# A change to a kernel

A Trainium2 kernel in raw Bass. Each change is traced through the code before it is run; then its result is given, and at the end why.

## The inputs

From the reference program:

~~~python
kernel_name = 'mk_seq_preln_d1_jaxref_r8_8eafc3'
~~~

The reference program's inputs, by name, type and shape:

~~~text
L0_attn_x: float32 [8, 512, 128]
L0_attn_in_proj_w: float32 [256, 128]
L0_attn_conv_w: float32 [128, 8]
L0_attn_conv_b: float32 [128]
L0_attn_x_proj_w: float32 [40, 128]
L0_attn_dt_proj_w: float32 [128, 8]
L0_attn_dt_proj_b: float32 [128]
L0_attn_A_log: float32 [128, 16]
L0_attn_D_param: float32 [128]
L0_attn_out_proj_w: float32 [128, 128]
L0_attn_ln1_g: float32 [128]
L0_attn_ln1_b: float32 [128]
L0_attn_ln2_g: float32 [128]
L0_attn_ln2_b: float32 [128]
L0_attn_w1: float32 [512, 128]
L0_attn_b1: float32 [512]
L0_attn_w2: float32 [128, 512]
L0_attn_b2: float32 [128]
L0_ffn_router_w: float32 [128, 8]
L0_ffn_w1: float32 [8, 128, 256]
L0_ffn_w2: float32 [8, 256, 128]
~~~

## The kernel

This version passes the check below. Parts that the changes do not touch are left out, as marked.

~~~python
import concourse.bass as bass
from concourse import mybir
from contextlib import ExitStack
FP32 = mybir.dt.float32
FP32R = mybir.dt.float32r
BF16 = mybir.dt.bfloat16
ALU = mybir.AluOpType
ACT = mybir.ActivationFunctionType
AX = mybir.AxisListType
NB, T, D = 8, 512, 128
P = 128
NT = T // P
NS = 16
KC = 8
HF = 4
NE, FE = 8, 2
EPS_LN, EPS_TOP = 1e-5, 1e-9
BCP = 96
V_CONVB, V_DTB, V_D, V_G1, V_B1, V_G2, V_B2, V_FB, V_ALOG = 0, 1, 2, 3, 4, 5, 6, 7, 11
NV = V_ALOG + NS
R_DBX, R_H, R_HC = 2, 4, 8
FIRST_ROUND, FULL_FROM, FULL_TO, ROUNDS = -2, 4, NB - 2, NB + 3
NORMS, FRONT, SCAN, MIDDLE, EXPERT, TAIL = range(6)
def stages(i):
    out = []
    for b in (i + 2, i + 1, i, i - 1, i - 2, i - 3):
        if isinstance(b, int) and not 0 <= b < NB:
            b = None
        out.append(b)
    return out
def rounds(engine, body):
    for i in range(FIRST_ROUND, FULL_FROM):
        body(i)
    with engine.Fori(FULL_FROM, FULL_TO) as i:
        body(i)
    for i in range(FULL_TO, ROUNDS):
        body(i)
def mamba_moe(nc, x, vecs, in_wT, conv_rows, xbc_wT, xdt_w, dt_wT, out_wT, w1T, w2T, b2, router_w,
              moe_w1, moe_w2, identity, select, tie_limit, out):
    ctx = ExitStack()
    with ctx:
        def sb(name, shape, dt=FP32):
            return ctx.enter_context(nc.sbuf_tensor(name, shape, dt))
        def sem(name):
            return ctx.enter_context(nc.semaphore(name))
        vec = sb("vec", [P, NV])
        inw = sb("inw", [P, 2 * D])
        convw = [sb(f"convw{k}", [P, KC, D], FP32R) for k in range(2)]
        zw = [sb(f"zw{k}", [P, D], FP32R) for k in range(2)]
# ... lines 50 to 60 left out
        m2w = sb("m2w", [P, NE, FE, D])
        ident = sb("ident", [P, P])
        sel = sb("sel", [BCP, 2 * NS], BF16)
        tie = sb("tie", [P, NE * NE])
        expA = sb("expA", [P, NS])
        negA = sb("negA", [P, NS])
        neghalf = sb("neghalf", [P, NT])
        xs = sb("xs", [P, NB * T])
        xa = sb("xa", [P, 4 * T])
        xc = sb("xc", [P, 2 * T])
        zs = sb("zs", [P, 2 * T])
        delta = sb("delta", [P, 2 * T])
        u = sb("u", [P, 2 * T])
        bc = sb("bc", [BCP, 2 * T], BF16)
        cw = sb("cw", [P, NB * NT * NE])
        stat = [sb(f"stat{k}", [P, NT, 6]) for k in range(4)]
        mv = [sb(f"mv{k}", [P, NT, 2]) for k in range(4)]
        vare = [sb(f"vare{k}", [P, NT]) for k in range(4)]
        rstd = [sb(f"rstd{k}", [P, NT]) for k in range(4)]
        xn1 = sb("xn1", [P, T])
        xnT = [sb(f"xnT{k}", [P, KC - 1 + T], FP32R) for k in range(2)]
        resid = sb("resid", [BCP, T])
        midp = sb("midp", [BCP, T], BF16)
        reld = sb("reld", [P, T])
        expd = sb("expd", [P, T])
        lnd = sb("lnd", [P, T])
# ... lines 87 to 93 left out
        x1 = sb("x1", [P, T])
        xn2 = sb("xn2", [P, T])
# ... lines 96 to 111 left out
        convf = hm[:, 0:KC * D // T, :].rearrange("p a (k e) -> p (a k) e", e=D)
        m1w = hid[:, :, :].rearrange("p k (e f) -> p (k e) f", f=FE * P)
        def bank(name):
            return ctx.enter_context(nc.psum_tensor(name, [P, T], FP32))
# ... lines 116 to 118 left out
        pO = bank("pO")
        w_loaded, x0_loaded, xr_loaded, wb_loaded = sem("w_loaded"), sem("x0_loaded"), sem("xr_loaded"), sem("wb_loaded")
        consts_set, expA_done, negA_done, convw_done = sem("consts_set"), sem("expA_done"), sem("negA_done"), sem("convw_done")
        deltaw_mm, deltaw_done = sem("deltaw_mm"), sem("deltaw_done")
        stats_done = [sem(f"stats_done{k}") for k in range(4)]
        mv_done = [sem(f"mv_done{k}") for k in range(4)]
        vare_done = [sem(f"vare_done{k}") for k in range(4)]
        rstd_done = [sem(f"rstd_done{k}") for k in range(4)]
        norm_done = [sem(f"norm_done{k}") for k in range(4)]
        t1_mm, xnfull_done, xnhi_done, xnlo_done, conv_mm, xc_done = (
            sem("t1_mm"), sem("xnfull_done"), sem("xnhi_done"), sem("xnlo_done"), sem("conv_mm"), sem("xc_done"))
        convf_done, zw_split = sem("convf_done"), sem("zw_split")
        z_mm, zs_done, bc_mm, bchi_done = sem("z_mm"), sem("zs_done"), sem("bc_mm"), sem("bchi_done")
        resid_done, midp_done, bc_done = sem("resid_done"), sem("midp_done"), sem("bc_done")
        delta_mm, delta_read, expd_done, lnd_done = sem("delta_mm"), sem("delta_read"), sem("expd_done"), sem("lnd_done")
# ... lines 134 to 139 left out
        yg_done, out_mm, x1_done, xb_done, xx_done = sem("yg_done"), sem("out_mm"), sem("x1_done"), sem("xb_done"), sem("xx_done")
        t2_mm, x2T_done, hid_mm, hid_done, ffn_mm, res_done = (
            sem("t2_mm"), sem("x2T_done"), sem("hid_mm"), sem("hid_done"), sem("ffn_mm"), sem("res_done"))
        t3_mm, x3hi_done, x3T_done = sem("t3_mm"), sem("x3hi_done"), sem("x3T_done")
# ... lines 144 to 150 left out
        def of(t, b, n=T):
            places = t.shape[1] // n
            return t[:, bass.ds((b if places == NB else b % places) * n, n)]
        def tok(ap, j):
            return ap[:, j * D:(j + 1) * D]
        def apart(engine):
            engine.sem_inc(parted[engine.engine], 1)
        def B_bank(n):
            return pBC[2 * n % 3 if n < NS - 1 else 2]
        def C_bank(n):
            return pBC[(2 * n + 1) % 3 if n != NS - 2 else 0]
        def state_at(st, m):
            return (st[SCAN], m) if m < NS else (st[FRONT], m - NS)
        def slot_in(st, busy, idle):
            return busy if st[SCAN] is not None else idle
        FRONT_LOADS = 9
        BACK_LOADS = 7
# ... lines 168 to 172 left out
        def _(sp):
            sp.dma_start(xs4[:, 0], xv[:, 0]).then_inc(x0_loaded, 16)
            sp.dma_start(vec[:, :], vecs).then_inc(w_loaded, 16)
            sp.dma_start(ident[:, :], identity).then_inc(w_loaded, 16)
            sp.dma_start(inw[:, :], in_wT).then_inc(w_loaded, 16)
            sp.dma_start(convb, conv_rows.unsqueeze(0).broadcast_to([P, KC, D])).then_inc(w_loaded, 16)
            sp.dma_start(xbcw[:, :], xbc_wT).then_inc(w_loaded, 16)
            sp.dma_start(xdtw[:, :], xdt_w).then_inc(w_loaded, 16)
            sp.dma_start(dtw[:, :], dt_wT).then_inc(w_loaded, 16)
            sp.dma_start(sel[:, :], select).then_inc(w_loaded, 16)
            sp.dma_start(tie[:, :], tie_limit).then_inc(w_loaded, 16)
            sp.dma_start(xs4[:, 1:NB], xv[:, 1:NB]).then_inc(xr_loaded, 16)
            sp.dma_start(outw[:, :], out_wT).then_inc(wb_loaded, 16)
            sp.dma_start(f1w[:, :], w1T).then_inc(wb_loaded, 16)
            sp.dma_start(f2w[:, :, :], w2T).then_inc(wb_loaded, 16)
            sp.dma_start(b2all[:, :], b2.broadcast_to([P, D])).then_inc(wb_loaded, 16)
            sp.dma_start(rw[:, :], router_w).then_inc(wb_loaded, 16)
            sp.dma_start(m1w, moe_w1).then_inc(wb_loaded, 16)
            sp.dma_start(m2w[:, :, :, :], moe_w2).then_inc(wb_loaded, 16)
            with sp.Fori(0, NB) as b:
                sp.wait_ge(acc_done, b * NE + NE)
                sp.dma_start(ov[:, bass.ds(b, 1)], xs4[:, bass.ds(b, 1)]).then_inc(stored, 16)
            sp.wait_ge(stored, 16 * NB)
        HIDDEN_AT = [2, 4, 6, 8, 10, 12, 14, 16]
        SILU_AT = [3, 5, 7, 9, 11, 13, 15, 17]
        OUT_AT = [5, 7, 9, 11, 13, 15, 17, 19]
        WEIGH_AT = [6, 8, 10, 12, 14, 16, 18, 20]
        CONV_AT = (14, 14, 14, 15, 15, 16, 16, 16)
        FFN_AT = (12, 12, 13, 13)
        BANK = dict(t1=0, conv=0, bc=0, delta=0, z=0, h3=0, t3=1, router=1, out=1, t2=1, h0=1, h1=1, h2=1, ffn=1)
        def z_bank(st):
            return slot_in(st, BANK["z"], 1 - BANK["z"])
        def experts_at(slots, n, st):
            for e, slot in enumerate(slots):
                if slot < NS and slot == n and st[EXPERT] is not None:
                    yield st[EXPERT], e
                if slot >= NS and slot - NS == n and st[TAIL] is not None:
                    yield st[TAIL], e
        @block.tensor
        def _(pe):
# ... lines 213 to 220 left out
            def bank_of(st, k):
                return z_bank(st) if turns[k][0] == "z" else turns[k][3]
            def wait_bank(i, k):
                for back in range(1, 2 * len(turns)):
                    j = k - back
                    r = i if j >= 0 else i - 1
                    if isinstance(r, int) and r < FIRST_ROUND:
                        return
                    _, _, stage, _, read, per, nth = turns[j % len(turns)]
                    b = stages(r)[stage]
                    if bank_of(stages(r), j % len(turns)) == bank_of(stages(i), k) and b is not None:
                        pe.wait_ge(read, b * per + nth)
                        return
            def transpose4(dst, src, done):
                for j in range(NT):
                    last = nc.tensor.transpose(tok(dst, j), tok(src, j), ident[:, :])
                last.then_inc(done, 1)
# ... lines 238 to 301 left out
            def broadcast(row, bank, b, done):
                nc.tensor.matmul(bank[:, :], sel[:, row:row + 1].broadcast_to([BCP, P]), of(bc, b), start=True, stop=True).then_inc(done, 1)
            def broadcast_B(b, n):
                later = not isinstance(b, int) or b >= 1
# ... lines 306 to 317 left out
            def broadcast_C(b, n):
                if n == 0:
                    if not isinstance(b, int) or b >= 1:
                        pe.wait_ge(cs_done, b * NS)
                elif n == NS - 2:
                    pe.wait_ge(cs_done, b * NS + n)
                else:
                    pe.wait_ge(dBx_done, b * NS + n)
                broadcast(NS + n, C_bank(n), b, C_mm)
            def expert_hidden(b, e):
                if e == 0:
                    pe.wait_ge(x3T_done, b + 1)
                    if isinstance(b, int) and b == 0:
                        pe.wait_ge(m1w_split, 2)
                for f in range(FE):
                    if not isinstance(b, int) or b * NE + e >= 1:
                        pe.wait_ge(silu_done, b * NE * FE + e * FE + f - 1)
                    for k, (w, a) in enumerate(((0, 0), (1, 0), (0, 1))):
                        last = nc.tensor.matmul(pH[f][:, :], m1wp[w][:, e, f * P:(f + 1) * P], x3T[a][:, :],
                                                start=(k == 0), stop=(k == 2))
                    last.then_inc(ehid_mm, 1)
            def expert_out(b, e):
                pe.wait_ge(silu_done, b * NE * FE + e * FE + 2)
                if not isinstance(b, int) or b * NE + e >= 1:
                    pe.wait_ge(ym_done, b * NE + e)
                for j in range(NT):
                    for f in range(FE):
                        last = nc.tensor.matmul(tok(pO, j), hm[:, (e % 2) * FE + f, j * P:(j + 1) * P], m2w[:, e, f, :],
                                                start=(f == 0), stop=(f == FE - 1))
                last.then_inc(eout_mm, 1)
            def experts(st, n):
                for b, e in experts_at(HIDDEN_AT, n, st):
                    expert_hidden(b, e)
                for b, e in experts_at(OUT_AT, n, st):
                    expert_out(b, e)
            def body(i):
                st = stages(i)
                if isinstance(i, int) and i == 1:
                    pe.wait_ge(wb_loaded, 16 * BACK_LOADS)
                for n in range(NS):
                    b, m = state_at(st, n + 1)
                    if b is not None:
                        broadcast_C(b, m)
                    b, m = state_at(st, n + 2)
                    if b is not None:
                        broadcast_B(b, m)
                    if st[SCAN] is None and n == 2:
                        experts(st, n)
                    for k, (name, slots, stage, *_) in enumerate(turns):
                        for part, slot in enumerate(slots):
                            b = st[stage] if slot < NS else st[stage + 1]
                            if slot % NS == n and b is not None:
                                if part == 0:
                                    wait_bank(i, k)
                                product(st, name, b, part)
                    if not (st[SCAN] is None and n == 2):
                        experts(st, n)
            rounds(pe, body)
        @block.scalar
        def _(act):
            act.wait_ge(w_loaded, 16 * FRONT_LOADS)
            nc.scalar.activation(expA[:, :], vec[:, V_ALOG:V_ALOG + NS], ACT.Exp).then_inc(expA_done, 1)
            act.wait_ge(deltaw_mm, 1)
            nc.scalar.activation(deltaw[:, :], pG[0][:, 0:D], ACT.Copy).then_inc(deltaw_done, 1)
            DECAYS_AFTER = {13: (16, 17, 18)}
            def decays_before(i):
                if isinstance(i, int) and i == NB - 2:
                    return {4: (12, 13), 5: (14, 15), 14: (19, 20, 21), 15: (22, 23)}
                if isinstance(i, int) and i == NB - 1:
                    return {4: (8, 9, 10), 5: (11, 12), 10: (13, 14, 15)}
                return {4: (12, 13), 5: (14, 15), 14: (19, 20, 21, 22, 23), 15: (24, 25, 26, 27)}
            def decay(b, n):
                if n == 0:
                    act.wait_ge(delta_done, b + 1)
                    if isinstance(b, int) and b == 0:
                        act.wait_ge(negA_done, 1)
                if not isinstance(b, int) or b >= 1:
                    act.wait_ge(scan_done, (b - 1) * NS + n + 1)
                apart(act)
                nc.scalar.activation(dA[:, n, :], of(delta, b), ACT.Exp,
                                     scale=negA[:, n:n + 1]).then_inc(dA_done, 1)
            def body(i):
                st = stages(i)
                norms, front, middle, expert = st[NORMS], st[FRONT], st[MIDDLE], st[EXPERT]
                for n in range(NS):
                    b, m = state_at(st, n + 1)
                    if b is not None:
                        act.wait_ge(C_mm, b * NS + m + 1)
                        if not isinstance(b, int) or NS * b + m >= R_H:
                            act.wait_ge(hC_done, b * NS + m - R_H + 1)
                        nc.scalar.activation(cs[:, m % R_H, :], C_bank(m)[:, :], ACT.Copy).then_inc(cs_done, 1)
                    if norms is not None and n == 12:
                        act.wait_ge(t1_mm, norms + 1)
                        nc.scalar.activation(xn1[:, :], pG[BANK["t1"]][:, :], ACT.Identity,
                                             scale=vec[:, V_G1:V_G1 + 1], bias=vec[:, V_B1:V_B1 + 1]).then_inc(xnfull_done, 1)
                        if isinstance(norms, int) and norms == 0:
                            act.wait_ge(consts_set, 1)
                        else:
                            act.wait_ge(z_mm, norms)
                            act.wait_ge(conv_mm, norms)
                        act.wait_ge(xnfull_done, norms + 1)
                        nc.scalar.activation(xnT[0][:, KC - 1:], xn1[:, :], ACT.Copy).then_inc(xnhi_done, 1)
                    if expert is not None and n == 1:
                        act.wait_ge(t3_mm, expert + 1)
                        if not isinstance(expert, int) or expert >= 1:
                            act.wait_ge(ehid_mm, expert * NE * FE)
                        nc.scalar.activation(x3T[0][:, :], pG[BANK["t3"]][:, :], ACT.Copy).then_inc(x3hi_done, 1)
                    if front is not None and n == 2:
# ... lines 426 to 432 left out
                        nc.scalar.activation(of(xc, front), pG[BANK["conv"]][:, :], ACT.Silu,
                                             bias=vec[:, V_CONVB:V_CONVB + 1]).then_inc(xc_done, 1)
                    if front is not None and n == slot_in(st, 6, 8):
                        act.wait_ge(z_mm, front + 1)
# ... lines 437 to 444 left out
                    if front is not None and n == 3:
                        bias = vec[:, V_DTB:V_DTB + 1]
                        act.wait_ge(delta_mm, front + 1)
                        nc.scalar.activation(expd[:, :], pG[BANK["delta"]][:, :], ACT.Abs, bias=bias)
                        nc.scalar.activation(reld[:, :], pG[BANK["delta"]][:, :], ACT.Relu, bias=bias).then_inc(delta_read, 1)
                    if middle is not None and n == 6:
                        act.wait_ge(t2_mm, middle + 1)
                        nc.scalar.activation(x2T[:, :], pG[BANK["t2"]][:, :], ACT.Identity, scale=vec[:, V_G2:V_G2 + 1],
                                             bias=vec[:, V_B2:V_B2 + 1]).then_inc(x2T_done, 1)
                    if front is not None and n == 4:
                        act.wait_ge(delta_read, front + 1)
                        nc.scalar.activation(expd[:, :], expd[:, :], ACT.Exp, scale=-1.0).then_inc(expd_done, 1)
                    if front is not None and n == slot_in(st, 8, 4):
                        act.wait_ge(expd_done, front + 1)
                        nc.scalar.activation(lnd[:, :], expd[:, :], ACT.Ln, bias=1.0).then_inc(lnd_done, 1)
                    if expert is not None and n == 5:
                        act.wait_ge(rlog_done, expert + 1)
                        nc.scalar.activation(rexp[:, :, :], rlog[:, :, :], ACT.Exp).then_inc(rexp_done, 1)
                    for m in decays_before(i).get(n, ()):
                        b, m = state_at(st, m)
                        if b is not None:
                            decay(b, m)
                    for b, e in experts_at(SILU_AT, n, st):
                        for f in range(FE):
                            act.wait_ge(ehid_mm, b * NE * FE + e * FE + f + 1)
# ... lines 470 to 472 left out
                    if middle is not None and 7 <= n < 7 + HF:
# ... lines 474 to 477 left out
                        nc.scalar.activation(hid[:, k, :], pG[BANK[f"h{k}"]][:, :], ACT.Relu,
                                             bias=vec[:, V_FB + k:V_FB + k + 1]).then_inc(hid_done, 1)
                    if front is not None and n == 10:
                        act.wait_ge(resid_done, front + 1)
                        nc.scalar.activation(midp[64:96, :], resid[64:96, :], ACT.Copy).then_inc(midp_done, 1)
                        apart(act)
                        nc.scalar.activation(bc[32:64, bass.ds(front % 2 * T, T)], resid[32:64, :], ACT.Copy).then_inc(bc_done, 1)
                    for m in DECAYS_AFTER.get(n, ()):
                        b, m = state_at(st, m)
                        if b is not None:
                            decay(b, m)
            rounds(act, body)
        @block.vector
        def _(dve):
            for part in xnT:
                nc.vector.memset(part[:, 0:KC - 1].bitcast(FP32), 0.0)
            nc.vector.memset(neghalf[:, :], -0.5).then_inc(consts_set, 1)
            def split(parts, whole, done):
                nc.vector.tensor_copy(parts[0], whole).then_inc(done, 1)
                dve.wait_ge(done, 1)
                nc.vector.tensor_tensor(parts[1], whole, parts[0].bitcast(FP32), ALU.subtract).then_inc(done, 1)
            def statistics(k, b, src):
                apart(dve)
                for j in range(NT):
                    last = nc.vector.bn_stats(stat[k][:, j, :], tok(src, j))
                last.then_inc(stats_done[k], 1)
            def gather(k, b):
                dve.wait_ge(stats_done[k], b + 1)
                apart(dve)
                for j in range(NT):
                    last = nc.vector.bn_aggr(mv[k][:, j, :], stat[k][:, j, :])
                last.then_inc(mv_done[k], 1)
            def normalise(k, b, dst, src):
                dve.wait_ge(rstd_done[k], b + 1)
                apart(dve)
                for j in range(NT):
                    last = nc.vector.tensor_scalar(tok(dst, j), tok(src, j), mv[k][:, j, 0:1], rstd[k][:, j:j + 1],
                                                   ALU.subtract, ALU.mult)
                last.then_inc(norm_done[k], 1)
            def drive(b, n):
                if n == 0:
                    dve.wait_ge(u_done, b + 1)
                dve.wait_ge(B_mm, b * NS + n + 1)
                if not isinstance(b, int) or NS * b + n >= R_DBX:
                    dve.wait_ge(scan_done, b * NS + n - R_DBX + 1)
                nc.vector.tensor_tensor(dBx[:, n % R_DBX, :], of(u, b), B_bank(n)[:, :], ALU.mult).then_inc(dBx_done, 1)
            SUM_AT = (7, 11, 13)
            def sum_pairs(b, q):
                a = 4 * q % R_HC
                dve.wait_ge(hC_done, b * NS + 4 * q + 4)
                if not isinstance(b, int) or 4 * b + q >= 1:
                    dve.wait_ge(ysum_done, 4 * b + q)
                nc.vector.tensor_tensor(quad[:, :, :], hC[:, a:a + 2, :], hC[:, a + 2:a + 4, :], ALU.add).then_inc(quad_done, 1)
            def sum_quad(b, q):
                dve.wait_ge(quad_done, 4 * b + q + 1)
                nc.vector.tensor_tensor(quad[:, 0, :], quad[:, 0, :], quad[:, 1, :], ALU.add).then_inc(quarter_done, 1)
            def sum_total(b, q):
                dve.wait_ge(quarter_done, 4 * b + q + 1)
                if q == 0:
                    if not isinstance(b, int) or b >= 1:
                        dve.wait_ge(out_mm, b)
                    nc.vector.scalar_tensor_tensor(out=ysum[:, :], in0=of(xc, b), scalar=vec[:, V_D:V_D + 1],
                                                   in1=quad[:, 0, :], op0=ALU.mult, op1=ALU.add).then_inc(ysum_done, 1)
                else:
                    nc.vector.tensor_tensor(ysum[:, :], ysum[:, :], quad[:, 0, :],
                                            ALU.add).then_inc(ysum_done, 1)
            def router_head(b):
                dve.wait_ge(router_mm, b + 1)
                logits = pG[BANK["router"]][:, 0:NT * NE].rearrange("p (j e) -> p j e", j=NT)
                nc.vector.tensor_reduce(rmax[:, :], logits, AX.X, ALU.max).then_inc(rchain, 1)
                dve.wait_ge(rchain, R_CHAIN * b + 1)
                nc.vector.tensor_tensor(rlog[:, :, :], logits, rmax[:, :].unsqueeze(2).broadcast_to([P, NT, NE]),
                                        ALU.subtract).then_inc(rlog_done, 1)
            def router_tail(b):
                count = [1]
                def link(op):
                    count[0] += 1
                    op.then_inc(rchain, 1)
                    dve.wait_ge(rchain, R_CHAIN * b + count[0])
                def over_experts(t):
                    return t[:, :].unsqueeze(2).broadcast_to([P, NT, NE])
# ... lines 559 to 574 left out
                nc.vector.tensor_tensor(of(cw, b, NT * NE).rearrange("p (j e) -> p j e", j=NT), topp[:, :, :],
                                        over_experts(tinv), ALU.mult).then_inc(cw_done, 1)
            def weigh(b, e):
                dve.wait_ge(eout_mm, b * NE + e + 1)
                if e == 0:
                    dve.wait_ge(cw_done, b + 1)
                if not isinstance(b, int) or b * NE + e >= 2:
                    dve.wait_ge(acc_done, b * NE + e - 1)
                w = of(cw, b, NT * NE).rearrange("p (j e) -> p j e", j=NT)[:, :, e:e + 1].broadcast_to([P, NT, D])
                nc.vector.tensor_tensor(ym[:, e % 2, :].rearrange("p (j d) -> p j d", j=NT),
                                        pO[:, :].rearrange("p (j d) -> p j d", j=NT), w, ALU.mult).then_inc(ym_done, 1)
            def body(i):
                st = stages(i)
                norms, front, scan, middle, expert = st[:TAIL]
                for n in range(NS):
# ... lines 590 to 593 left out
                        sum_quad(scan, SUM_AT.index(n - 1))
                    if middle is not None and n == 3:
                        dve.wait_ge(x1_done, middle + 1)
                        statistics(2, middle, x1)
                    if norms is not None and n == 4:
                        gather(0, norms)
                    if norms is not None and n == slot_in(st, 9, 5):
                        dve.wait_ge(norm_done[0], norms + 1)
                        statistics(1, norms, of(xa, norms))
                    if middle is not None and n == 15:
                        gather(3, middle)
                    if scan is not None:
                        dve.wait_ge(dBx_done, scan * NS + n + 1)
                        dve.wait_ge(dA_done, scan * NS + n + 1)
                        if not isinstance(scan, int) or NS * scan + n >= R_H:
                            dve.wait_ge(hC_done, scan * NS + n - R_H + 1)
                        nc.vector.tensor_tensor_scan(hs[:, n % R_H, :], dA[:, n, :], dBx[:, n % R_DBX, :], 0.0,
                                                     ALU.mult, ALU.add).then_inc(scan_done, 1)
                    if middle is not None and n == 3:
                        gather(2, middle)
                    if norms is not None and n == slot_in(st, 9, 5):
                        gather(1, norms)
                    if scan is not None and n - 1 in SUM_AT:
                        sum_total(scan, SUM_AT.index(n - 1))
                    if n == 5 and expert is not None:
                        router_tail(expert)
                    if n == 8 and front is not None:
                        dve.wait_ge(bchi_done, front + 1)
                        nc.vector.tensor_tensor(resid[:, :], pG[BANK["bc"]][0:BCP, :], of(bc, front),
                                                ALU.subtract).then_inc(resid_done, 1)
                    for b, e in experts_at(WEIGH_AT, n, st):
                        weigh(b, e)
# ... lines 626 to 629 left out
                    if n == 1 and expert is not None:
                        dve.wait_ge(x3hi_done, expert + 1)
                        nc.vector.tensor_tensor(x3T[1][:, :], pG[BANK["t3"]][:, :], x3T[0][:, :].bitcast(FP32),
                                                ALU.subtract).then_inc(x3T_done, 1)
                    if n == 2 and middle is not None:
                        dve.wait_ge(out_mm, middle + 1)
                        if not isinstance(middle, int) or middle >= 1:
                            dve.wait_ge(xx_done, middle)
                        nc.vector.tensor_tensor(x1[:, :], of(xa, middle), pG[BANK["out"]][:, :], ALU.add).then_inc(x1_done, 1)
                    if n == 4:
                        if middle is not None:
                            if not isinstance(middle, int) or middle >= 1:
                                dve.wait_ge(t3_mm, middle)
                            normalise(2, middle, xn2, x1)
                        if expert is not None:
                            router_head(expert)
                    if n == slot_in(st, 8, 5) and front is not None:
                        dve.wait_ge(expd_done, front + 1)
                        apart(dve)
                        nc.vector.tensor_scalar(of(delta, front), expd[:, :], 1.0, None, ALU.add).then_inc(onepd_done, 1)
                    if n == 11 and front is not None:
                        dve.wait_ge(midp_done, front + 1)
                        nc.vector.tensor_tensor(bc[64:96, bass.ds(front % 2 * T, T)], resid[64:96, :], midp[64:96, :],
                                                ALU.subtract).then_inc(bc_done, 1)
                    if n == slot_in(st, 9, 5) and front is not None:
                        dve.wait_ge(onepd_done, front + 1)
                        dve.wait_ge(lnd_done, front + 1)
                        nc.vector.scalar_tensor_tensor(out=lnd[:, :], in0=of(delta, front), scalar=-1.0, in1=lnd[:, :],
                                                       op0=ALU.add, op1=ALU.subtract).then_inc(g_done, 1)
                        dve.wait_ge(g_done, front + 1)
                        dve.wait_ge(limit_done, front + 1)
# ... lines 661 to 668 left out
                    if isinstance(i, int) and i == FIRST_ROUND + 1 and n == 12:
                        dve.wait_ge(expA_done, 1)
                        nc.vector.tensor_scalar(negA[:, :], expA[:, :], -1.0, None, ALU.mult).then_inc(negA_done, 1)
                        dve.wait_ge(wb_loaded, 16 * BACK_LOADS)
                        split([w[:, :] for w in rwp], rw[:, :], rw_split)
                        split([w[:, :, :] for w in m1wp], m1w, m1w_split)
                    if n == slot_in(st, 8, 4) and norms is not None:
                        normalise(0, norms, of(xa, norms), of(xs, norms))
                    if n == slot_in(st, 11, 6) and norms is not None:
                        if not isinstance(norms, int) or norms >= 1:
                            dve.wait_ge(xnhi_done, norms)
                            dve.wait_ge(xnlo_done, norms)
                        normalise(1, norms, xn1, of(xa, norms))
                        if isinstance(i, int) and i == FIRST_ROUND:
                            dve.wait_ge(convf_done, 1)
                            split([w[:, :, :] for w in convw], convf, convw_done)
                            split([w[:, :] for w in zw], inw[:, D:2 * D], zw_split)
                    if n == 14 and middle is not None:
                        dve.wait_ge(ffn_mm, middle + 1)
                        dve.wait_ge(xx_done, middle + 1)
                        nc.vector.tensor_tensor(of(xs, middle), of(xs, middle), pG[BANK["ffn"]][:, :], ALU.add).then_inc(res_done, 1)
                        dve.wait_ge(res_done, middle + 1)
                        statistics(3, middle, of(xs, middle))
                    if scan is not None and n in SUM_AT:
                        sum_pairs(scan, SUM_AT.index(n))
                    if n == 15 and middle is not None:
                        dve.wait_ge(t2_mm, middle + 1)
                        normalise(3, middle, xn2, of(xs, middle))
            rounds(dve, body)
        @block.gpsimd
        def _(pool):
            pool.wait_ge(consts_set, 1)
            def inverse_deviation(k, b):
                pool.wait_ge(mv_done[k], b + 1)
                apart(pool)
                nc.gpsimd.tensor_scalar(vare[k][:, :], mv[k][:, :, 1], EPS_LN, 1.0, ALU.add, ALU.mult).then_inc(vare_done[k], 1)
                pool.wait_ge(vare_done[k], b + 1)
                nc.gpsimd.tensor_tensor(rstd[k][:, :], vare[k][:, :], neghalf[:, :], ALU.pow).then_inc(rstd_done[k], 1)
            def add_expert(b, e):
                pool.wait_ge(ym_done, b * NE + e + 1)
                if not isinstance(b, int) or b * NE + e >= 1:
                    pool.wait_ge(acc_done, b * NE + e)
                apart(pool)
                nc.gpsimd.tensor_tensor(of(xs, b), of(xs, b), ym[:, e % 2, :], ALU.add).then_inc(acc_done, 1)
            def body(i):
                st = stages(i)
                norms, front, scan, middle = st[NORMS], st[FRONT], st[SCAN], st[MIDDLE]
                for n in range(NS):
                    if scan is not None:
                        pool.wait_ge(scan_done, scan * NS + n + 1)
                        pool.wait_ge(cs_done, scan * NS + n + 1)
                        if not isinstance(scan, int) or NS * scan + n >= R_HC:
                            pool.wait_ge(quad_done, 4 * scan + n // 4 - 1)
                        nc.gpsimd.tensor_tensor(hC[:, n % R_HC, :], hs[:, n % R_H, :], cs[:, n % R_H, :],
                                                ALU.mult).then_inc(hC_done, 1)
                    if n == 0 and middle is not None:
                        pool.wait_ge(ysum_done, 4 * middle + 4)
                        apart(pool)
                        nc.gpsimd.tensor_tensor(ysum[:, :], ysum[:, :], of(zs, middle), ALU.mult).then_inc(yg_done, 1)
                    if n == 3 and middle is not None:
                        inverse_deviation(2, middle)
                    if n == 4 and middle is not None:
                        pool.wait_ge(xb_done, middle + 1)
                        apart(pool)
                        nc.gpsimd.tensor_tensor(of(xs, middle), of(xs, middle), x1[:, :], ALU.add).then_inc(xx_done, 1)
                    if n == 11 and front is not None:
                        pool.wait_ge(norm_done[0], front + 1)
                        if isinstance(front, int) and front == 0:
                            pool.wait_ge(wb_loaded, 16 * BACK_LOADS)
                        apart(pool)
                        whole = of(xs, front).rearrange("p (j d) -> p j d", j=NT)
                        nc.gpsimd.tensor_tensor(whole, whole, b2all[:, :].unsqueeze(1).broadcast_to([P, NT, D]),
                                                ALU.add).then_inc(xb_done, 1)
                    if n == 4 and norms is not None:
                        inverse_deviation(0, norms)
                    if n == slot_in(st, 9, 4) and norms is not None:
                        inverse_deviation(1, norms)
                        if isinstance(i, int) and i == FIRST_ROUND:
                            pool.wait_ge(w_loaded, 16 * FRONT_LOADS)
                            nc.gpsimd.tensor_tensor(convf, inw[:, 0:D].unsqueeze(1).broadcast_to([P, KC, D]),
                                                    convb, ALU.mult).then_inc(convf_done, 1)
                    if n == slot_in(st, 7, 5) and front is not None:
                        pool.wait_ge(expd_done, front + 1)
                        apart(pool)
                        nc.gpsimd.tensor_tensor(of(u, front), expd[:, :], expd[:, :], ALU.mult).then_inc(limit_done, 1)
                        nc.gpsimd.tensor_tensor(reld[:, :], reld[:, :], expd[:, :], ALU.add).then_inc(relu_e_done, 1)
                    if n == slot_in(st, 10, 5) and front is not None:
                        pool.wait_ge(glim_done, front + 1)
                        pool.wait_ge(relu_e_done, front + 1)
                        apart(pool)
                        nc.gpsimd.tensor_tensor(of(delta, front), reld[:, :], lnd[:, :], ALU.subtract).then_inc(delta_done, 1)
                        pool.wait_ge(delta_done, front + 1)
                        apart(pool)
                        nc.gpsimd.tensor_tensor(of(u, front), of(delta, front), of(xc, front), ALU.mult).then_inc(u_done, 1)
                    if n == 14 and middle is not None:
                        inverse_deviation(3, middle)
                    for b, e in experts_at(WEIGH_AT, n, st):
                        add_expert(b, e)
                    if n == 12 and norms is not None:
                        pool.wait_ge(xnhi_done, norms + 1)
                        nc.gpsimd.tensor_tensor(xnT[1][:, KC - 1:], xn1[:, :], xnT[0][:, KC - 1:].bitcast(FP32),
                                                ALU.subtract).then_inc(xnlo_done, 1)
            rounds(pool, body)
R_CHAIN = 8
def kernel(**inputs):
# ... lines 774 to 804 left out
    args = [nc.dram_tensor(f"in_{k}", v.shape, mybir.dt.from_np(v.dtype), kind="ExternalInput").ap()
            for k, v in arrays.items()]
    out = nc.dram_tensor("out_0", (NB, T, D), FP32, kind="ExternalOutput").ap()
# ... lines 808 to 811 left out
~~~

## The check

Each version is built for the chip and then run in the instruction-level simulator with its race detector on. The run must end, and the outputs must be finite and agree with the reference within bounds. A version can fail by a data race, a semaphore race, a deadlock, NaN or inf, wrong values, a read of memory that it has not written, or a refusal by the build. The simulator fills memory that was never written with NaN and refuses most reads of bytes that still belong to an earlier tile.

## Change 1, to the kernel above

~~~diff
--- before.py
+++ after.py
@@ -15,6 +15,8 @@
 HF = 4
 NE, FE = 8, 2
 EPS_LN, EPS_TOP = 1e-5, 1e-9
+EPS_PAIR = EPS_LN * EPS_LN / (1.0 + EPS_LN)
+PAIR_GAIN = (1.0 + EPS_LN) ** -0.5
 BCP = 96
 V_CONVB, V_DTB, V_D, V_G1, V_B1, V_G2, V_B2, V_FB, V_ALOG = 0, 1, 2, 3, 4, 5, 6, 7, 11
 NV = V_ALOG + NS
@@ -64,7 +66,7 @@
         tie = sb("tie", [P, NE * NE])
         expA = sb("expA", [P, NS])
         negA = sb("negA", [P, NS])
-        neghalf = sb("neghalf", [P, NT])
+        gain1 = sb("gain1", [P, 1])
         xs = sb("xs", [P, NB * T])
         xa = sb("xa", [P, 4 * T])
         xc = sb("xc", [P, 2 * T])
@@ -75,8 +77,8 @@
         cw = sb("cw", [P, NB * NT * NE])
         stat = [sb(f"stat{k}", [P, NT, 6]) for k in range(4)]
         mv = [sb(f"mv{k}", [P, NT, 2]) for k in range(4)]
-        vare = [sb(f"vare{k}", [P, NT]) for k in range(4)]
         rstd = [sb(f"rstd{k}", [P, NT]) for k in range(4)]
+        shift = [sb(f"shift{k}", [P, NT]) for k in range(4)]
         xn1 = sb("xn1", [P, T])
         xnT = [sb(f"xnT{k}", [P, KC - 1 + T], FP32R) for k in range(2)]
         resid = sb("resid", [BCP, T])
@@ -122,8 +124,9 @@
         deltaw_mm, deltaw_done = sem("deltaw_mm"), sem("deltaw_done")
         stats_done = [sem(f"stats_done{k}") for k in range(4)]
         mv_done = [sem(f"mv_done{k}") for k in range(4)]
-        vare_done = [sem(f"vare_done{k}") for k in range(4)]
+        gain1_done = sem("gain1_done")
         rstd_done = [sem(f"rstd_done{k}") for k in range(4)]
+        shift_done = [sem(f"shift_done{k}") for k in range(4)]
         norm_done = [sem(f"norm_done{k}") for k in range(4)]
         t1_mm, xnfull_done, xnhi_done, xnlo_done, conv_mm, xc_done = (
             sem("t1_mm"), sem("xnfull_done"), sem("xnhi_done"), sem("xnlo_done"), sem("conv_mm"), sem("xc_done"))
@@ -396,6 +399,13 @@
                 apart(act)
                 nc.scalar.activation(dA[:, n, :], of(delta, b), ACT.Exp,
                                      scale=negA[:, n:n + 1]).then_inc(dA_done, 1)
+            def normalise(k, b, dst, src):
+                act.wait_ge(shift_done[k], b + 1)
+                apart(act)
+                for j in range(NT):
+                    last = nc.scalar.activation(tok(dst, j), tok(src, j), ACT.Identity,
+                                                scale=rstd[k][:, j:j + 1], bias=shift[k][:, j:j + 1])
+                last.then_inc(norm_done[k], 1)
             def body(i):
                 st = stages(i)
                 norms, front, middle, expert = st[NORMS], st[FRONT], st[MIDDLE], st[EXPERT]
@@ -406,10 +416,21 @@
                         if not isinstance(b, int) or NS * b + m >= R_H:
                             act.wait_ge(hC_done, b * NS + m - R_H + 1)
                         nc.scalar.activation(cs[:, m % R_H, :], C_bank(m)[:, :], ACT.Copy).then_inc(cs_done, 1)
+                    if norms is not None and n == slot_in(st, 7, 11):
+                        if not isinstance(norms, int) or norms >= 1:
+                            act.wait_ge(xnhi_done, norms)
+                            act.wait_ge(xnlo_done, norms)
+                        normalise(1, norms, xn1, of(xs, norms))
+                    if norms is not None and n == slot_in(st, 9, 11):
+                        if not isinstance(norms, int) or norms >= 4:
+                            act.wait_ge(x1_done, norms - 3)
+                        normalise(0, norms, of(xa, norms), of(xs, norms))
                     if norms is not None and n == 12:
                         act.wait_ge(t1_mm, norms + 1)
+                        if isinstance(norms, int) and norms == 0:
+                            act.wait_ge(gain1_done, 1)
                         nc.scalar.activation(xn1[:, :], pG[BANK["t1"]][:, :], ACT.Identity,
-                                             scale=vec[:, V_G1:V_G1 + 1], bias=vec[:, V_B1:V_B1 + 1]).then_inc(xnfull_done, 1)
+                                             scale=gain1[:, 0:1], bias=vec[:, V_B1:V_B1 + 1]).then_inc(xnfull_done, 1)
                         if isinstance(norms, int) and norms == 0:
                             act.wait_ge(consts_set, 1)
                         else:
@@ -460,6 +481,10 @@
                     if expert is not None and n == 5:
                         act.wait_ge(rlog_done, expert + 1)
                         nc.scalar.activation(rexp[:, :, :], rlog[:, :, :], ACT.Exp).then_inc(rexp_done, 1)
+                    if middle is not None and n == 5:
+                        if not isinstance(middle, int) or middle >= 1:
+                            act.wait_ge(t3_mm, middle)
+                        normalise(2, middle, xn2, x1)
                     for m in decays_before(i).get(n, ()):
                         b, m = state_at(st, m)
                         if b is not None:
@@ -486,12 +511,15 @@
                         b, m = state_at(st, m)
                         if b is not None:
                             decay(b, m)
+                    if middle is not None and n == 15:
+                        act.wait_ge(t2_mm, middle + 1)
+                        normalise(3, middle, xn2, of(xs, middle))
             rounds(act, body)
         @block.vector
         def _(dve):
             for part in xnT:
-                nc.vector.memset(part[:, 0:KC - 1].bitcast(FP32), 0.0)
-            nc.vector.memset(neghalf[:, :], -0.5).then_inc(consts_set, 1)
+                last = nc.vector.memset(part[:, 0:KC - 1].bitcast(FP32), 0.0)
+            last.then_inc(consts_set, 1)
             def split(parts, whole, done):
                 nc.vector.tensor_copy(parts[0], whole).then_inc(done, 1)
                 dve.wait_ge(done, 1)
@@ -507,13 +535,10 @@
                 for j in range(NT):
                     last = nc.vector.bn_aggr(mv[k][:, j, :], stat[k][:, j, :])
                 last.then_inc(mv_done[k], 1)
-            def normalise(k, b, dst, src):
+            def recentre(k, b):
                 dve.wait_ge(rstd_done[k], b + 1)
-                apart(dve)
-                for j in range(NT):
-                    last = nc.vector.tensor_scalar(tok(dst, j), tok(src, j), mv[k][:, j, 0:1], rstd[k][:, j:j + 1],
-                                                   ALU.subtract, ALU.mult)
-                last.then_inc(norm_done[k], 1)
+                nc.vector.scalar_tensor_tensor(out=shift[k][:, :], in0=mv[0 if k < 2 else k][:, :, 0], scalar=-1.0,
+                                               in1=rstd[k][:, :], op0=ALU.mult, op1=ALU.mult).then_inc(shift_done[k], 1)
             def drive(b, n):
                 if n == 0:
                     dve.wait_ge(u_done, b + 1)
@@ -597,9 +622,6 @@
                         statistics(2, middle, x1)
                     if norms is not None and n == 4:
                         gather(0, norms)
-                    if norms is not None and n == slot_in(st, 9, 5):
-                        dve.wait_ge(norm_done[0], norms + 1)
-                        statistics(1, norms, of(xa, norms))
                     if middle is not None and n == 15:
                         gather(3, middle)
                     if scan is not None:
@@ -611,8 +633,6 @@
                                                      ALU.mult, ALU.add).then_inc(scan_done, 1)
                     if middle is not None and n == 3:
                         gather(2, middle)
-                    if norms is not None and n == slot_in(st, 9, 5):
-                        gather(1, norms)
                     if scan is not None and n - 1 in SUM_AT:
                         sum_total(scan, SUM_AT.index(n - 1))
                     if n == 5 and expert is not None:
@@ -635,12 +655,14 @@
                         dve.wait_ge(out_mm, middle + 1)
                         if not isinstance(middle, int) or middle >= 1:
                             dve.wait_ge(xx_done, middle)
+                            dve.wait_ge(norm_done[2], middle)
                         nc.vector.tensor_tensor(x1[:, :], of(xa, middle), pG[BANK["out"]][:, :], ALU.add).then_inc(x1_done, 1)
                     if n == 4:
                         if middle is not None:
-                            if not isinstance(middle, int) or middle >= 1:
-                                dve.wait_ge(t3_mm, middle)
-                            normalise(2, middle, xn2, x1)
+                            recentre(2, middle)
+                        if norms is not None:
+                            recentre(1, norms)
+                            recentre(0, norms)
                         if expert is not None:
                             router_head(expert)
                     if n == slot_in(st, 8, 5) and front is not None:
@@ -672,17 +694,13 @@
                         dve.wait_ge(wb_loaded, 16 * BACK_LOADS)
                         split([w[:, :] for w in rwp], rw[:, :], rw_split)
                         split([w[:, :, :] for w in m1wp], m1w, m1w_split)
-                    if n == slot_in(st, 8, 4) and norms is not None:
-                        normalise(0, norms, of(xa, norms), of(xs, norms))
-                    if n == slot_in(st, 11, 6) and norms is not None:
-                        if not isinstance(norms, int) or norms >= 1:
-                            dve.wait_ge(xnhi_done, norms)
-                            dve.wait_ge(xnlo_done, norms)
-                        normalise(1, norms, xn1, of(xa, norms))
-                        if isinstance(i, int) and i == FIRST_ROUND:
-                            dve.wait_ge(convf_done, 1)
-                            split([w[:, :, :] for w in convw], convf, convw_done)
-                            split([w[:, :] for w in zw], inw[:, D:2 * D], zw_split)
+                    if isinstance(i, int) and i == FIRST_ROUND and n == 6:
+                        dve.wait_ge(w_loaded, 16 * FRONT_LOADS)
+                        nc.vector.tensor_scalar(gain1[:, :], vec[:, V_G1:V_G1 + 1], PAIR_GAIN, None,
+                                                ALU.mult).then_inc(gain1_done, 1)
+                        dve.wait_ge(convf_done, 1)
+                        split([w[:, :, :] for w in convw], convf, convw_done)
+                        split([w[:, :] for w in zw], inw[:, D:2 * D], zw_split)
                     if n == 14 and middle is not None:
                         dve.wait_ge(ffn_mm, middle + 1)
                         dve.wait_ge(xx_done, middle + 1)
@@ -692,18 +710,16 @@
                     if scan is not None and n in SUM_AT:
                         sum_pairs(scan, SUM_AT.index(n))
                     if n == 15 and middle is not None:
-                        dve.wait_ge(t2_mm, middle + 1)
-                        normalise(3, middle, xn2, of(xs, middle))
+                        recentre(3, middle)
             rounds(dve, body)
         @block.gpsimd
         def _(pool):
-            pool.wait_ge(consts_set, 1)
-            def inverse_deviation(k, b):
-                pool.wait_ge(mv_done[k], b + 1)
-                apart(pool)
-                nc.gpsimd.tensor_scalar(vare[k][:, :], mv[k][:, :, 1], EPS_LN, 1.0, ALU.add, ALU.mult).then_inc(vare_done[k], 1)
-                pool.wait_ge(vare_done[k], b + 1)
-                nc.gpsimd.tensor_tensor(rstd[k][:, :], vare[k][:, :], neghalf[:, :], ALU.pow).then_inc(rstd_done[k], 1)
+            def invert(k, b):
+                pool.wait_ge(mv_done[0 if k < 2 else k], b + 1)
+                if not isinstance(b, int) or b >= 1:
+                    pool.wait_ge(norm_done[k], b)
+                nc.gpsimd.tensor_scalar(rstd[k][:, :], mv[0 if k < 2 else k][:, :, 1], EPS_PAIR if k == 1 else EPS_LN, -0.5,
+                                        ALU.add, ALU.pow).then_inc(rstd_done[k], 1)
             def add_expert(b, e):
                 pool.wait_ge(ym_done, b * NE + e + 1)
                 if not isinstance(b, int) or b * NE + e >= 1:
@@ -725,14 +741,13 @@
                         pool.wait_ge(ysum_done, 4 * middle + 4)
                         apart(pool)
                         nc.gpsimd.tensor_tensor(ysum[:, :], ysum[:, :], of(zs, middle), ALU.mult).then_inc(yg_done, 1)
-                    if n == 3 and middle is not None:
-                        inverse_deviation(2, middle)
                     if n == 4 and middle is not None:
                         pool.wait_ge(xb_done, middle + 1)
                         apart(pool)
                         nc.gpsimd.tensor_tensor(of(xs, middle), of(xs, middle), x1[:, :], ALU.add).then_inc(xx_done, 1)
                     if n == 11 and front is not None:
                         pool.wait_ge(norm_done[0], front + 1)
+                        pool.wait_ge(norm_done[1], front + 1)
                         if isinstance(front, int) and front == 0:
                             pool.wait_ge(wb_loaded, 16 * BACK_LOADS)
                         apart(pool)
@@ -740,9 +755,6 @@
                         nc.gpsimd.tensor_tensor(whole, whole, b2all[:, :].unsqueeze(1).broadcast_to([P, NT, D]),
                                                 ALU.add).then_inc(xb_done, 1)
                     if n == 4 and norms is not None:
-                        inverse_deviation(0, norms)
-                    if n == slot_in(st, 9, 4) and norms is not None:
-                        inverse_deviation(1, norms)
                         if isinstance(i, int) and i == FIRST_ROUND:
                             pool.wait_ge(w_loaded, 16 * FRONT_LOADS)
                             nc.gpsimd.tensor_tensor(convf, inw[:, 0:D].unsqueeze(1).broadcast_to([P, KC, D]),
@@ -760,8 +772,6 @@
                         pool.wait_ge(delta_done, front + 1)
                         apart(pool)
                         nc.gpsimd.tensor_tensor(of(u, front), of(delta, front), of(xc, front), ALU.mult).then_inc(u_done, 1)
-                    if n == 14 and middle is not None:
-                        inverse_deviation(3, middle)
                     for b, e in experts_at(WEIGH_AT, n, st):
                         add_expert(b, e)
                     if n == 12 and norms is not None:
~~~

### Trace

1. Hunks in order, without judgement.
 - Constants `EPS_PAIR` and `PAIR_GAIN` are added.
 - `neghalf` [P,4] goes and `gain1` [P,1] arrives.
 - `vare[k]` goes and `shift[k]` [P,4] arrives, both FP32.
 - Semaphores: the four `vare_done` go; `gain1_done` and the four `shift_done` arrive.
 - Scalar: a local `normalise` waits on `shift_done[k]`, writes `xn1`, `xa` or `xn2`, and increments `norm_done[k]`. Calls stand at n = 7/11 (k=1), 9/11 (k=0), 5 (k=2) and 15 (k=3). The `t1` evacuation scales by `gain1`.
 - Vector: `consts_set` moves to the second `xnT` memset. `normalise` becomes `recentre`, which waits on `rstd_done[k]` and increments `shift_done[k]`. `statistics(1)` and `gather(1)` go. `x1` gains a wait on `norm_done[2]`. `gain1` and the weight splits sit at n == 6 of the first round.
 - Pool: `pool.wait_ge(consts_set, 1)` goes. `inverse_deviation` is replaced by the definition `invert`. The `xb` block gains a wait on `norm_done[1]`. The four `inverse_deviation` call sites are edited out.

2. `consts_set`. The old increment rode on the `neghalf` memset, the last of three on the Vector queue; it now rides on the `xnT[1]` memset, the last of two. Does the scalar wait on it still cover `xnT[0]`? The Trainium skill (ScalarE/VectorE queue notes in the PSUM page) states that these queues are strict FIFO and that an engine-attached update fires on completion, so the second memset's increment follows the first memset. The pads are written before `consts_set` reaches 1. The Pool wait protected only `neghalf`, which no longer exists.

3. Operands of the new instructions. `gain1` reads `vec` column `V_G1` after `dve.wait_ge(w_loaded, 16 * FRONT_LOADS)`, that is 144, which matches the nine loads on `w_loaded`: `vec`, `ident`, `inw`, `convb`, `xbcw`, `xdtw`, `dtw`, `sel`, `tie`. The scalar read of it follows `act.wait_ge(gain1_done, 1)`. An activation with [P,1] scale and bias is legal on ScalarE. `recentre` uses [P,4] SBUF operands on Vector, with column 0 of `mv` as a strided view; all start in partition 0, so no quadrant mismatch arises. SBUF changes are a few bytes per partition: `neghalf` 16 becomes 4, and `vare` equals `shift` in size.

4. The arithmetic of the pair. The second normalisation of a row normalised with variance v has variance v/(v+e). The combined factor is (v+e)^-1/2 · (v/(v+e)+e)^-1/2 = (v(1+e)+e²)^-1/2, which is (1+e)^-1/2 · (v+e²/(1+e))^-1/2. That equals `PAIR_GAIN` times the power with `EPS_PAIR`. The gain is folded into `gain1`. The mean is that of `mv[0]`, used for k=1 as well. The algebra is consistent.

5. Who increments `rstd_done`? `recentre` opens with `dve.wait_ge(rstd_done[k], b + 1)`. The sole increment printed is the end of
 `nc.gpsimd.tensor_scalar(rstd[k][:, :], ...).then_inc(rstd_done[k], 1)`
 inside `def invert(k, b)` on Pool. A definition emits nothing until called, so the question is where `invert` is called.

6. The Pool body after the diff, in order:
 - the `hC` multiply
 - n == 0: `yg`
 - n == 4, middle: `xx`
 - n == 11, front: `xb`
 - n == 4, norms: now only the `FIRST_ROUND` `convf` product
 - `limit`, `relu_e`
 - `delta`, `u`
 - `add_expert`
 - n == 12: `xnT[1]`

 No `invert(` occurs. The n == 3 call for k=2, the n == 4 call for k=0, the `slot_in(st, 9, 4)` call for k=1 and the n == 14 call for k=3 are each removed without a replacement.

7. Could a call stand in omitted lines? The Pool block of the base has no omission marker between `@block.gpsimd` and `rounds(pool, body)`. The hunk offsets also leave no room for an unseen addition. The hunk at -692/+710 ends with offset +16, and the next starts at -725/+741, again +16. It nets -1, giving -740/+755, +15. That nets -3, giving -760/+772, +12. `invert` is local to the Pool function, so the omitted Vector, Scalar and Tensor lines cannot call it by that name. The base, before the change, has `rstd_done` incremented only in `inverse_deviation`, in the printed lines.

8. First trip, i = -2. `stages(-2)` gives norms 0 and every other stage None. On Vector, n == 4 runs `gather(0, 0)` and then, further down, `recentre(1, 0)`. Its wait is `rstd_done[1] >= 1`, and the semaphore stays at 0. Vector stops there, before n == 6, so `gain1_done`, the `convw` and `zw` splits and `shift_done` never advance.

9. The other engines. Scalar first waits on `deltaw_mm` (its producer is in left-out Tensor lines). Once past that, i = -2 at n == 11 reaches `normalise(1, 0, ...)`, whose `act.wait_ge(shift_done[1], 1)` cannot pass. Pool runs `convf` at n == 4 and then waits at n == 12 for `xnhi_done >= 1`, which Scalar never produces. SP waits in its loop for `acc_done >= 8`. None can release another.

10. Anything failing before that point? Up to n == 4, Vector performs only memsets, statistics and the gather, unchanged apart from the `consts_set` carrier. Pool's early `convf` waits on `w_loaded` and is read only after `convf_done`. The early work shows no new unordered pair. The input read of `xs` for `statistics(0, ...)` is in left-out lines that the diff does not touch.

11. Remaining places, briefly. The `xa` slot reuse is guarded by `x1_done >= norms - 3` for a ring of four. `x1` rewriting is guarded by `norm_done[2] >= middle`, and `xs` by both `norm_done[0]` and `norm_done[1]` before the `b2` addition. None of these is reached.

12. Weighing: the missing `invert` calls leave `rstd_done[1]` at 0 against a wait for 1 in the first round, on every schedule. No race or wrong value is found ahead of it. The forecast is a hang with Vector stopped at `recentre(1, 0)` and the rest waiting behind it.

Verdict before the run: it deadlocks (chance of passing: 2 in 100).

### Result

The version deadlocked.

~~~text
DeadlockException: Deadlock detected!
simulate(): machine quiescent with 21 timeline(s) still parked — deadlock:
  core 0 I-100: parked on SemWait { wait: SyncWait { sync_type: semaphore, id: 128, ant_name: Some("norm_done1"), wait_mode: sem_ge_imm, wait_value: Some(1), wait_reg: None }, receive_overhead_ns: 29 }
  core 0 I-2422: parked on SemWait { wait: SyncWait { sync_type: semaphore, id: 124, ant_name: Some("shift_done1"), wait_mode: sem_ge_imm, wait_value: Some(1), wait_reg: None }, receive_overhead_ns: 4 }
  core 0 I-4186: parked on SemWait { wait: SyncWait { sync_type: semaphore, id: 120, ant_name: Some("rstd_done1"), wait_mode: sem_ge_imm, wait_value: Some(1), wait_reg: None }, receive_overhead_ns: 7 }
[cut]
~~~

## Trying a fix

Steps 5 to 9 found this: rstd_done1, waited for at 1, is Vector in recentre(1, 0); shift_done1 at 1 is Scalar in normalise(1, 0). norm_done1 at 1 is likely a left-out Tensor wait. The message is cut. All four invert calls need restoring.

~~~diff
--- before.py
+++ after.py
@@ -742,4 +742,6 @@
                         apart(pool)
                         nc.gpsimd.tensor_tensor(ysum[:, :], ysum[:, :], of(zs, middle), ALU.mult).then_inc(yg_done, 1)
+                    if n == 3 and middle is not None:
+                        invert(2, middle)
                     if n == 4 and middle is not None:
                         pool.wait_ge(xb_done, middle + 1)
@@ -756,4 +758,6 @@
                                                 ALU.add).then_inc(xb_done, 1)
                     if n == 4 and norms is not None:
+                        invert(1, norms)
+                        invert(0, norms)
                         if isinstance(i, int) and i == FIRST_ROUND:
                             pool.wait_ge(w_loaded, 16 * FRONT_LOADS)
@@ -773,4 +777,6 @@
                         apart(pool)
                         nc.gpsimd.tensor_tensor(of(u, front), of(delta, front), of(xc, front), ALU.mult).then_inc(u_done, 1)
+                    if n == 14 and middle is not None:
+                        invert(3, middle)
                     for b, e in experts_at(WEIGH_AT, n, st):
                         add_expert(b, e)
~~~

Each recentre gets its rstd_done increment once per block, and Pool's waits on norm_done look back to normalisations of the previous round; no cycle appears. The call at n == 3 also puts the read of x1 in the xx addition after x1_done, through mv_done[2]. Remaining risks are an unordered pair that rests on left-out lines, and wrong values from the folded pair. Both look small beside the restored chain. Chance of passing: 85 in 100.

The patched version was refused by the build.

~~~text
AssertionError: tensor_scalar on nc.gpsimd: op0=add and op1=pow must each be one of bypass, add, subtract, mult, max, min, is_equal, is_gt, is_ge, is_le, is_lt, the Pool engine's TENSOR_SCALAR op set (neuron-cc: NCC_IXCG966 "Instruction engine check failed (Pool)"; a bit-vector op pair is a Vector-engine-only form there, NCC_IBIR766). not_equal and the bit-vector ops run on nc.vector.tensor_scalar; divide, pow, mod and abs_max on neither engine's tensor_scalar
  line 787, in _: rounds(pool, body)
  line 35, in rounds: body(i)
  line 760, in body: invert(1, norms)
  line 721, in invert: nc.gpsimd.tensor_scalar(rstd[k][:, :], mv[0 if k < 2 else k][:, :, 1], EPS_PAIR if k == 1 else EPS_LN, -0.5,
~~~

### A second try, on top of the first

The first patch supplied the missing calls but fell short: emitting invert exposed a second fault that its uncalled definition had hidden. The message refuses nc.gpsimd.tensor_scalar with op0=add and op1=pow; pow is in neither engine's tensor_scalar set. The build stopped at invert(1, norms) on its n == 4 line, the first call in round -2, where only norms has a block. The change's ALU.add, ALU.pow line in invert set this off. The base added the epsilon with add and mult, waited on vare_done, then raised to neghalf by tensor_tensor, a form that builds. A repair can bring back those two steps, the wait between them, the neghalf tile, and Pool's wait for its memset. rstd can hold the intermediate sum, so vare need not return. The one definition serves all four calls, and no other printed tensor_scalar uses pow.

~~~diff
--- before.py
+++ after.py
@@ -67,4 +67,5 @@
         expA = sb("expA", [P, NS])
         negA = sb("negA", [P, NS])
+        neghalf = sb("neghalf", [P, NT])
         gain1 = sb("gain1", [P, 1])
         xs = sb("xs", [P, NB * T])
@@ -125,4 +126,5 @@
         stats_done = [sem(f"stats_done{k}") for k in range(4)]
         mv_done = [sem(f"mv_done{k}") for k in range(4)]
+        vare_done = [sem(f"vare_done{k}") for k in range(4)]
         gain1_done = sem("gain1_done")
         rstd_done = [sem(f"rstd_done{k}") for k in range(4)]
@@ -519,6 +521,6 @@
         def _(dve):
             for part in xnT:
-                last = nc.vector.memset(part[:, 0:KC - 1].bitcast(FP32), 0.0)
-            last.then_inc(consts_set, 1)
+                nc.vector.memset(part[:, 0:KC - 1].bitcast(FP32), 0.0)
+            nc.vector.memset(neghalf[:, :], -0.5).then_inc(consts_set, 1)
             def split(parts, whole, done):
                 nc.vector.tensor_copy(parts[0], whole).then_inc(done, 1)
@@ -715,10 +717,14 @@
         @block.gpsimd
         def _(pool):
+            pool.wait_ge(consts_set, 1)
             def invert(k, b):
                 pool.wait_ge(mv_done[0 if k < 2 else k], b + 1)
                 if not isinstance(b, int) or b >= 1:
                     pool.wait_ge(norm_done[k], b)
-                nc.gpsimd.tensor_scalar(rstd[k][:, :], mv[0 if k < 2 else k][:, :, 1], EPS_PAIR if k == 1 else EPS_LN, -0.5,
-                                        ALU.add, ALU.pow).then_inc(rstd_done[k], 1)
+                apart(pool)
+                nc.gpsimd.tensor_scalar(rstd[k][:, :], mv[0 if k < 2 else k][:, :, 1], EPS_PAIR if k == 1 else EPS_LN, 1.0,
+                                        ALU.add, ALU.mult).then_inc(vare_done[k], 1)
+                pool.wait_ge(vare_done[k], b + 1)
+                nc.gpsimd.tensor_tensor(rstd[k][:, :], rstd[k][:, :], neghalf[:, :], ALU.pow).then_inc(rstd_done[k], 1)
             def add_expert(b, e):
                 pool.wait_ge(ym_done, b * NE + e + 1)
~~~

Both Pool operations now use the base's operator pairs, and the wait on vare_done orders the in-place power after the sum. The wait on norm_done[k] already frees rstd before the sum is written, and rstd_done rises only after the power. Four more semaphores and 16 bytes per partition are small additions. What remains is a race or wrong value in the moved normalisations, which no run has reached yet; left-out lines keep that from being excluded. Chance of passing: 83 in 100.

The patched version passed the check.

The run confirms that the calls and the two-step power let every round end with values in bounds; it was not run on a chip. The patch cures both faults and keeps the paired normalisation on Scalar. It gives up the one-instruction power: `neghalf`, `vare_done` and Pool's wait on `consts_set` return. No run tested a hunk alone, so the need for the restored `apart(pool)` is not proven. The reading of `norm_done1` was a guess at left-out Tensor lines.

## Why change 1 failed

The deciding rule comes from the code: a wait needs an emitted increment, and a definition emits nothing. The base was protected by its four `inverse_deviation` calls. A chip would hang too: the Trainium skill's page on debugging hangs names unsatisfiable semaphore waits as a cause. Not run there.

The second rule comes from the build: Pool's `tensor_scalar` takes only the listed operations, and `pow` is not among them. The base kept `pow` in `tensor_tensor`. The uncalled `invert` never put its instruction before that assertion.

The trace in hindsight. The forecast was right, and steps 5 to 8 decided it. One detail of step 9 is wrong but harmless: Scalar's first wait is on `w_loaded`, and the wait on `deltaw_mm` comes after it. That step predicted the Scalar wait on `shift_done[1]`, conditional on passing left-out Tensor lines; the first run supports it. It left Tensor untraced, and the `norm_done1` waiter is likely there.

Step 3 checked the new Scalar and Vector operands but not the `ALU.add, ALU.pow` pair inside `invert`, and the run of the first try exposed that second fault. Step 10 rested on left-out lines for `statistics(0, ...)`. The first run did not exercise the guards in step 11; the patched version ran through them and passed.

To carry over. When a change replaces a helper that increments a semaphore and deletes its call sites, look for an emitted instruction, on whichever engine, that raises the semaphore and does not itself come behind the wait that needs it; a definition alone emits nothing. Check the uncalled body too, since the build has not yet judged its instructions.
